# A change to a kernel

A Trainium2 kernel in raw Bass. Each change is traced through the code before it is run; then its result is given, and at the end why.

## The inputs

The reference program's inputs, by name, type and shape:

~~~text
x: float32 [6250, 128]
src: int32 [106250]
dst: int32 [106250]
edge_attr_64: float32 [106250, 64]
edge_weight: float32 [106250]
L0_gnn_W1: float32 [128, 192]
L0_gnn_b1: float32 [128]
L0_gnn_W2: float32 [128, 128]
L0_gnn_b2: float32 [128]
L0_gnn_Wih: float32 [384, 128]
L0_gnn_bih: float32 [384]
L0_gnn_Whh: float32 [384, 128]
L0_gnn_bhh: float32 [384]
L1_gnn_W: float32 [128, 128]
L1_gnn_bias: float32 [128]
L2_gnn_W: float32 [128, 128]
L2_gnn_b: float32 [128]
L2_gnn_prelu_w: float32 [1]
L3_gnn_W1: float32 [128, 256]
L3_gnn_b1: float32 [256]
L3_gnn_W2: float32 [256, 256]
L3_gnn_b2: float32 [256]
L3_gnn_W3: float32 [256, 128]
L3_gnn_b3: float32 [128]
~~~

## The kernel

This version passes the check below. Parts that the changes do not touch are left out, as marked.

~~~python
from contextlib import ExitStack
import concourse.bass as bass
from concourse import mybir
P = 128
N = 6250
E = 106250
FD = 128
ED = 64
HID = 256
NB = (N + P - 1) // P
NP = NB * P
TS = 16
PT = TS // 2
STEPS = -(-E // (P * TS))
T = STEPS * TS
# ... lines 16 to 22 left out
CB = 7
CHUNKS = NB // CB
# ... lines 25 to 28 left out
I32 = mybir.dt.int32
# ... lines 30 to 32 left out
AX = mybir.AxisListType
def free_at_first(eng, *sems):
    for sem in sems:
        eng.sem_inc(sem, 1)
class Chain:
    def __init__(self, eng, sem):
        self.eng, self.sem, self.n = eng, sem, 0
    def step(self, ins):
        self.n += 1
        ins.then_inc(self.sem, 1)
        self.eng.wait_ge(self.sem, self.n)
def wait_apart(eng, sem, value, passed):
    eng.wait_ge(sem, value)
    eng.sem_inc(passed, 1)
def per_row(col, n):
    return col.unsqueeze(2).to_broadcast([col.shape[0], col.shape[1], n])
def per_block(row, k):
    return row.unsqueeze(1).to_broadcast([row.shape[0], k, row.shape[1]])
def build(nc, a, out):
    with ExitStack() as ctx:
        def sb(name, shape, dt=F32, c=ctx):
            return c.enter_context(nc.sbuf_tensor(name, shape, dt))
        phase_sems = []
        def sem(name):
            phase_sems.append(nc.alloc_semaphore(name=name))
            return phase_sems[-1]
# ... lines 59 to 67 left out
        iota_row = sb("iota_row", [P, P])
        ident = sb("ident", [P, P])
        ones = sb("ones", [P, P])
# ... lines 71 to 90 left out
        w1xT = sb("w1xT", [P, FD])
# ... lines 92 to 100 left out
        prelu = biases[:, 3 * FD + 2 * HID:3 * FD + 2 * HID + 1]
# ... lines 102 to 104 left out
        with ExitStack() as c:
# ... lines 106 to 117 left out
            ps_rep = c.enter_context(nc.psum_tensor("ps_rep", [P, 2, 1024], F32))
# ... lines 119 to 122 left out
            with nc.Block() as block:
                @block.sync
                def _(sp):
                    sp.dma_start(rows_i[:], a["dst_rows"]).then_inc(rows_in, 16)
                    sp.dma_start(src_i[:], a["src_cols"]).then_inc(edges_in, 16)
                    sp.dma_start(dst_i[:], a["dst_cols"]).then_inc(edges_in, 16)
                    sp.dma_start(weight[:], a["w_cols"]).then_inc(edges_in, 16)
# ... lines 130 to 132 left out
                    for to, name in loads:
                        sp.dma_start(to[:], a[name]).then_inc(weights_in, 16)
                    sp.wait_ge(edges_in, 48)
                    sp.wait_ge(weights_in, 16 * len(loads))
# ... lines 137 to 141 left out
                def _(dve):
                    chain = Chain(dve, a_dve)
                    nc.vector.memset(ones[:], 1.0).then_inc(ones_done, 1)
# ... lines 145 to 152 left out
                    for q, v in enumerate((lo, hi)):
                        nc.vector.tensor_tensor(diag[:, q], per_block(ident[:], TR // P), per_row(v[:], P),
                                                ALU.mult).then_inc(diags_done, 1)
# ... lines 156 to 161 left out
                    chain.step(nc.vector.tensor_tensor(span[:], rep[:, 1, 0:T], rep[:, 0, 0:T], ALU.subtract))
                    chain.step(nc.vector.tensor_reduce(span_m[:], span[:], AX.X, ALU.max))
# ... lines 164 to 167 left out
                    chain.step(nc.vector.tensor_scalar(span_m[:], span_m[:], 1.0, None, ALU.add))
# ... lines 169 to 174 left out
                def _(pe):
                    pe.wait_ge(ones_done, 1)
                    pe.wait_ge(diags_done, 2)
                    for q in range(2):
                        for b in range(TR // P):
                            mm = nc.tensor.matmul(ps_rep[:, q, b * P:(b + 1) * P], ones[:], diag[:, q, b, :],
                                                  start=True, stop=True)
                    mm.then_inc(rep_done, 1)
                    pe.wait_ge(weights_in, 16 * 12)
                    nc.tensor.matmul(ps_w[:, 0, 0:3 * FD], w2[:], wihT[:], start=True, stop=True)
                    nc.tensor.matmul(ps_w[:, 1, 0:3 * FD], b2r[:], wihT[:], start=True, stop=True).then_inc(wmul_done, 1)
        with ExitStack() as c:
            src_blk = sb("src_blk", [P, T], F32, c)
            src_row = sb("src_row", [P, T], F32, c)
            dst_blk = sb("dst_blk", [P, T], F32, c)
            dst_row = sb("dst_row", [P, T], F32, c)
            place_i = sb("place_i", [P, T], I32, c)
# ... lines 192 to 209 stand in the diff
                col = sb("col", [P, 1], F32, c2)
                col_i = sb("col_i", [P, 1], I32, c2)
                tile_i = sb("tile_i", [NB, GTR], I32, c2)
                tile_f = sb("tile_f", [NB, GTR], F32, c2)
# ... lines 214 to 220 stand in the diff
                xt_in = sem("xt_in")
# ... lines 222 to 232 stand in the diff
                    @block.sync
                    def _(sp):
                        sp.dma_start(xT[:], a["x_feat"]).then_inc(xt_in, 16)
                        sp.wait_ge(holes_set, 2)
                        sp.dma_start(groups.rearrange("(p t) w -> p (t w)", p=P),
                                     holes[:].rearrange("p t w -> p (t w)")).then_inc(holes_out, 16)
                        sp.wait_ge(holes_out, 16)
                        sp.wait_ge(xt_in, 16)
                    @block.gpsimd
                    def _(pool):
                        nc.gpsimd.memset(holes[:, :, 0], HOLE).then_inc(holes_set, 1)
# ... lines 244 to 257 stand in the diff
                        for idx, blk, row in ((src_i, src_blk, src_row), (dst_i, dst_blk, dst_row)):
                            chain.step(nc.vector.tensor_scalar(before_i[:], idx[:], 7, None, ALU.arith_shift_right))
# ... lines 260 to 266 left out
                        chain.step(nc.vector.tensor_copy(tile_f[:], tile_i[:]))
                        chain.step(nc.vector.tensor_scalar(tri[:], iota_row[:], col[:, 0:1], None, ALU.is_gt))
# ... lines 269 to 275 stand in the diff
                                nc.vector.tensor_tensor(in_blk[:, h], per_block(iota_row[:, 0:NB], TS),
                                                        per_row(src_blk[:, bass.ds(t0, TS)], NB),
                                                        ALU.is_equal).then_inc(blk_ready[h], 1)
                            for h in range(2):
                                t0 = i * (2 * TS) + h * TS
                                dve.wait_ge(blk_counted[h], i + 1)
                                nc.vector.tensor_copy(count[:, bass.ds(t0, TS)],
                                                      ps_cnt[0:NB, h, 0:TS]).then_inc(counts_read[h], 1)
                        for h in range(2):
                            dve.wait_ge(counts_read[h], PSTEPS // 2 + 1)
                        chain.step(nc.vector.tensor_tensor_scan(upto[:], ones_t[:], count[:], 0.0, ALU.mult, ALU.add))
                        chain.step(nc.vector.tensor_scalar(size[:, 0:1], upto[:, T - 1:T], float(P - 1), None, ALU.add))
# ... lines 288 to 293 left out
                        chain.step(nc.vector.tensor_tensor(size[:, 3:4], size[:, 2:3], size[:, 1:2], ALU.add))
                        nc.vector.tensor_scalar(ended[:], tile_f[:], size[:, 3:4], None,
# ... lines 296 to 326 stand in the diff
                            for h in range(2):
                                pe.wait_ge(blk_ready[h], i + 1)
                                pe.wait_ge(counts_read[h], i + 1)
                                for t in range(TS):
                                    mm = nc.tensor.matmul(ps_cnt[0:NB, h, t:t + 1], in_blk[:, h, t, :], ones_b[:],
                                                          start=True, stop=True)
                                mm.then_inc(blk_counted[h], 1)
# ... lines 334 to 336 left out
                        pe.wait_ge(ended_ready, 1)
                        for q in range(2):
# ... lines 339 to 354 stand in the diff
                deg_src = sb("deg_src", [P, 2, PT, P], BF16, c2)
                deg_dst = sb("deg_dst", [P, 2, PT, 2, P], F32, c2)
                blk_src = sb("blk_src", [P, 2, PT, NB], BF16, c2)
                blk_dst = sb("blk_dst", [P, 2, PT, NB], F32, c2)
                deg_t = sb("deg_t", [NB, 3, P], F32, c2)
                deg = sb("deg", [P, 4, NB], F32, c2)
                zero = sb("zero", [P, 2 * P], F32, c2)
                p_sb = sb("p_sb", [P, NB, FD], F32, c2)
                ps_src = c2.enter_context(nc.psum_tensor("ps_src", [P, 512], F32))
# ... lines 364 to 369 stand in the diff
                hots_ready = [sem(f"hots_ready{h}") for h in range(2)]
                hots_used = [sem(f"hots_used{h}") for h in range(2)]
                deg_done, degt_ready, degT_done = sem("deg_done"), sem("degt_ready"), sem("degT_done")
                zero_set, deg_cleared = sem("zero_set"), sem("deg_cleared")
                p_mul, p_read, p_out, root_in, root_out = sem("p_mul"), sem("p_read"), sem("p_out"), sem("root_in"), sem("root_out")
                passed = sem("passed_put")
                PG = [(j, min(4, NB - j)) for j in range(0, NB, 4)]
                with nc.Block() as block:
                    @block.gpsimd
                    def _(pool):
                        with pool.Fori(0, STEPS) as i:
                            for h in range(2):
                                wait_apart(pool, put_ready[h], i * 2 + 2, passed)
                                for t in range(PT):
                                    pool.indirect_dma_start(
                                        groups, bass.IndirectOffsetOnAxis(idx_buf[:, h, t:t + 1].bitcast(U32), 0),
                                        rec_buf[:, h, t, :], None).then_inc(put[h], 16)
                        for h in range(2):
                            pool.wait_ge(put[h], 16 * PT * STEPS)
                    @block.scalar
# ... lines 390 to 395 stand in the diff
                            fill(0, h)
                        with act.Fori(1, STEPS) as i:
                            for h in range(2):
                                act.wait_ge(put[h], i * (16 * PT))
# ... lines 400 to 403 left out
                    def _(sp):
                        sp.wait_ge(p_read, len(PG))
                        sp.dma_start(p_table.rearrange("(b p) f -> p b f", p=P), p_sb[:]).then_inc(p_out, 16)
                        sp.wait_ge(p_out, 16)
# ... lines 408 to 420 stand in the diff
                                nc.vector.tensor_tensor(deg_src[:, h], per_block(iota_row[:], PT),
                                                        per_row(src_row[:, bass.ds(t0, PT)], P),
                                                        ALU.is_equal).then_inc(hots_ready[h], 1)
                                nc.vector.tensor_tensor(blk_src[:, h], per_block(iota_row[:, 0:NB], PT),
                                                        per_row(src_blk[:, bass.ds(t0, PT)], NB),
                                                        ALU.is_equal).then_inc(hots_ready[h], 1)
                                nc.vector.tensor_tensor(blk_dst[:, h], per_block(iota_row[:, 0:NB], PT),
                                                        per_row(dst_blk[:, bass.ds(t0, PT)], NB),
                                                        ALU.is_equal).then_inc(hots_ready[h], 1)
                                nc.vector.tensor_tensor(deg_dst[:, h, :, 0, :], per_block(iota_row[:], PT),
                                                        per_row(dst_row[:, bass.ds(t0, PT)], P),
                                                        ALU.is_equal).then_inc(deg_eq, 1)
                                dve.wait_ge(deg_eq, i * 2 + (h + 1))
# ... lines 434 to 439 stand in the diff
                            "b (q r) -> b q r", r=P)).then_inc(degt_ready, 1)
                        dve.wait_ge(degT_done, 1)
                        chain.step(nc.vector.tensor_copy(indeg[:], ps_deg[:, NB:2 * NB]))
                        chain.step(nc.vector.tensor_scalar(deg[:, 1, :], indeg[:], 1.0, None, ALU.add))
                        chain.step(nc.vector.tensor_tensor(deg[:, 0, :], deg[:, 1, :], ps_deg[:, 0:NB], ALU.add))
                        chain.step(nc.vector.tensor_scalar(deg[:, 2, :], ps_deg[:, 2 * NB:3 * NB], 1.0, None, ALU.add))
# ... lines 446 to 450 left out
                        chain.step(nc.vector.reciprocal(dis2[:], deg[:, 1, :]))
                        chain.step(nc.vector.reciprocal(dis3[:], deg[:, 2, :]))
# ... lines 453 to 470 stand in the diff
                                    nc.tensor.matmul(ps_src[0:NB, 0:P], blk_src[:, h, t, :], deg_src[:, h, t, :],
                                                     start=False, stop=False)
                                    mm = nc.tensor.matmul(ps_dst[0:NB, 0:2 * P], blk_dst[:, h, t, :],
                                                          deg_dst[:, h, t].rearrange("p q r -> p (q r)"),
                                                          start=False, stop=False)
# ... lines 476 to 481 stand in the diff
                        mm.then_inc(degT_done, 1)
        clear_sems()
        x = sb("x", [P, NB, FD])
        acc = sb("acc", [P, 2, NP + W])
        def sparse_pass(name, table, F, idx, local_src, first_src, tiles, TH, win, weights=None, rounds=True,
                        messages=None, loads=()):
            K = F // P
            steps = tiles // (2 * TH)
            with ExitStack() as c:
                ring = sb(f"ring_{name}", [P, 2, TH, F], F32, c)
                idx_buf = sb(f"idx_buf_{name}", [P, 2, TH], I32, c)
                hot = sb(f"hot_{name}", [P, 2, TH, win], F32, c)
                pa = c.enter_context(nc.psum_tensor(f"pa_{name}", [P, 2, max(512, TH * K * win)], F32))
                if messages:
                    edge = sb(f"edge_{name}", [ED + 1, 2, TH * P], F32, c)
                    msg = sb(f"msg_{name}", [P, 2, TH, FD], F32, c)
                    pm = c.enter_context(nc.psum_tensor(f"pm_{name}", [P, 2, TH * FD], F32))
# ... lines 499 to 518 left out
                with nc.Block() as block:
# ... lines 520 to 556 left out
                    if messages:
                        @block.sync
                        def _(sp):
                            for to, what in loads:
                                sp.dma_start(to, what).then_inc(loaded, 16)
                            def a_round(v):
                                with sp.Fori(0, steps) as i:
                                    done = v * steps + i
                                    for h in range(2):
                                        sp.wait_ge(pre_done[h], done + 1)
# ... lines 567 to 569 left out
                            if loads:
                                sp.wait_ge(loaded, 16 * len(loads))
                    @block.tensor
                    def _(pe):
                        free_at_first(pe, *summed)
                        def edge_part(done, h):
                            pe.wait_ge(edge_in[h], done * 16 + 16)
                            pe.wait_ge(pre_done[h], done + 1)
                            for t in range(TH):
                                mm = nc.tensor.matmul(pm[:, h, t * FD:(t + 1) * FD], edge[:, h, t * P:(t + 1) * P],
                                                      w1eT[:], start=True, stop=True)
                            mm.then_inc(edge_mul[h], 1)
                        def sum_part(done, h):
# ... lines 583 to 588 left out
                            rows = msg if messages else ring
                            for t in range(TH):
                                for k in range(K):
                                    at = (t * K + k) * win
                                    mm = nc.tensor.matmul(pa[:, h, at:at + win], rows[:, h, t, k * P:(k + 1) * P],
                                                          hot[:, h, t, :], start=True, stop=True)
                            mm.then_inc(summed[h], 1)
# ... lines 596 to 612 left out
                    def _(dve):
                        free_at_first(dve, *added, *(pre_done if messages else []))
                        setup = 0
                        if rounds:
                            nc.vector.tensor_scalar(local[:], local0[:], float(W), None, ALU.add).then_inc(round_set, 1)
                            nc.vector.tensor_scalar(first[:], first0[:], float(-W), None, ALU.add).then_inc(round_set, 1)
# ... lines 619 to 622 left out
                        def a_round(v):
# ... lines 624 to 632 left out
                            def one_hots(i, h):
                                done = v * steps + i
                                t0 = i * (2 * TH) + h * TH
# ... lines 636 to 642 left out
                                nc.vector.tensor_tensor(hot[:, h], hot[:, h],
                                                        per_row(weights[:, bass.ds(t0, TH)], win),
                                                        ALU.mult).then_inc(hot_ready[h], 1)
                            def message_sum(i, h):
# ... lines 647 to 649 left out
                                nc.vector.tensor_tensor(msg[:, h].rearrange("p t f -> p (t f)"), pm[:, h],
                                                        ring[:, h].rearrange("p t f -> p (t f)"),
                                                        ALU.add).then_inc(pre_done[h], 1)
                            def add_sums(i, h):
                                done = v * steps + i
                                t0 = i * (2 * TH) + h * TH
# ... lines 656 to 659 left out
                                for t in range(TH):
                                    to = acc[:, 0:K, bass.ds(ats[t], win)]
                                    add = nc.vector.tensor_tensor(
                                        to, to, pa[:, h, t * K * win:(t + 1) * K * win].rearrange(
                                            "p (k n) -> p k n", k=K), ALU.add)
                                    if t < TH - 1:
                                        add.then_inc(add_chain, 1)
                                        dve.wait_ge(add_chain, done * (2 * (TH - 1)) + (h * (TH - 1) + t + 1))
                                    else:
                                        add.then_inc(added[h], 1)
                            if messages:
# ... lines 671 to 674 left out
                                with dve.Fori(1, steps) as i:
# ... lines 676 to 682 left out
                            else:
                                with dve.Fori(0, steps) as i:
# ... lines 685 to 687 left out
                                        add_sums(i, h)
                        loops(dve, a_round)
        def dense(name, F, weights, kind, dis_in, bias, dis_out, table, last=False, xT=None):
# ... lines 691 to 697 stand in the diff
                po = c.enter_context(nc.psum_tensor(f"po_{name}", [P, nbuf, CB * F if kind != "gru" else 512], F32))
                pt = c.enter_context(nc.psum_tensor(f"pt_{name}", [P, 2, 512], F32))
                conv_done, conv_read, d_dve = sem(f"conv_done_{name}"), sem(f"conv_read_{name}"), sem(f"d_dve_{name}")
# ... lines 701 to 707 stand in the diff
                        for ch in range(CHUNKS):
                            for b in range(CB):
                                j = ch * CB + b
                                s = slice(j * P, (j + 1) * P)
                                if kind == "gru":
                                    n = ch * CB + b
                                    if n >= 2:
                                        pe.wait_ge(conv_read, n - 1)
                                    o = po[:, n % 2, :]
                                    for cols, terms in (
                                            (slice(0, 2 * FD), [(xT[:, s], whhT[:, 0:2 * FD]),
                                                                (acc[:, 0, s], wcT[:, 0:2 * FD])]),
                                            (slice(2 * FD, 3 * FD), [(acc[:, 0, s], wcT[:, 2 * FD:])]),
                                            (slice(3 * FD, 4 * FD), [(xT[:, s], whhT[:, 2 * FD:])])):
                                        nc.tensor.matmul(o[:, cols], ones[0:1, :], gru_bias[:, cols],
                                                         start=True, stop=False)
                                        for q, (node_part, w) in enumerate(terms):
                                            mm = nc.tensor.matmul(o[:, cols], node_part, w, start=False,
                                                                  stop=(q == len(terms) - 1))
                                    mm.then_inc(conv_done, 1)
                                else:
                                    if ch and b == 0:
                                        pe.wait_ge(conv_read, ch)
                                    for q, (w, k) in enumerate(weights):
                                        mm = nc.tensor.matmul(po[:, 0, b * F:(b + 1) * F], acc[:, k, s], w,
                                                              start=(q == 0), stop=(q == len(weights) - 1))
                            if kind != "gru":
                                mm.then_inc(conv_done, 1)
                            if not last:
                                pe.wait_ge(rows_ready, ch + 1)
                                for q, (k, b0, n) in enumerate(TP):
                                    m = ch * len(TP) + q
                                    if m >= 2:
# ... lines 741 to 747 stand in the diff
                        n_in = 0
                        for ch in range(CHUNKS):
                            def ask(fn):
                                nonlocal n_in
                                n_in += 1
                                act.wait_ge(act_in, n_in)
                                fn().then_inc(act_out, 1)
                            if kind == "gru":
# ... lines 756 to 762 stand in the diff
                                    act.wait_ge(turned, ch * len(TP) + q + 1)
                                    nc.scalar.copy(acc[:, k, (ch * CB + b0) * P:(ch * CB + b0 + n) * P],
                                                   pt[:, (ch * len(TP) + q) % 2, 0:n * P]).then_inc(turned_read, 1)
                    @block.sync
                    def _(sp):
                        for ch in range(CHUNKS):
# ... lines 769 to 775 stand in the diff
                                             x[:, js, :]).then_inc(rows_out, 16)
                            else:
                                full = N // P
                                sp.dma_start(out[ch * CB * P:full * P, :].rearrange("(b p) f -> p b f", p=P),
                                             x[:, ch * CB:full, :]).then_inc(rows_out, 16)
                                sp.dma_start(out[full * P:N, :], x[0:N - full * P, full, :]).then_inc(rows_out, 16)
                        sp.wait_ge(rows_out, 16 * (CHUNKS + last))
                    @block.vector
                    def _(dve):
                        chain = Chain(dve, d_dve)
                        n_ask = 0
                        def ask(ins):
                            nonlocal n_ask
                            n_ask += 1
                            ins.then_inc(act_in, 1)
                            dve.wait_ge(act_out, n_ask)
                        V = nc.vector
# ... lines 793 to 801 stand in the diff
                                for b in range(CB):
                                    n = ch * CB + b
                                    dve.wait_ge(conv_done, n + 1)
                                    V.scalar_tensor_tensor(out=t1[:, b, :], in0=bv[:], scalar=indeg[:, n:n + 1],
                                                           in1=po[:, n % 2, :], op0=ALU.mult, op1=ALU.add
                                                           ).then_inc(conv_read, 1)
                                dve.wait_ge(conv_read, (ch + 1) * CB)
                                r, z, i_n, h_n = (t1[:, :, q * FD:(q + 1) * FD] for q in range(4))
                                n_ask += 1
                                chain.step(V.tensor_copy(small[:, 0, :], dis_out[:, js]))
                                V.tensor_copy(small[:, 1, :], dis_out[:, js]).then_inc(act_in, 1)
                                dve.wait_ge(act_out, n_ask)
                                chain.step(V.tensor_tensor(h_n, h_n, r, ALU.mult))
                                ask(V.tensor_tensor(i_n, i_n, h_n, ALU.add))
# ... lines 816 to 851 stand in the diff
            sparse_pass("l0", p_table, FD, src_i, local, first_i, T, 8, W, messages=a["edge_feat"],
                        loads=[(xT2[:], a["x_feat"]), (x[:], a["x_nodes"])])
            gb = sb("gb", [1, 3 * FD], F32, c)
            again_in, gb_done = sem("again_in"), sem("gb_done")
            with nc.Block() as block:
                @block.sync
                def _(sp):
                    sp.dma_start(gru_bias[:, 0:3 * FD], a["bih"]).then_inc(again_in, 16)
                    sp.dma_start(gb[:], a["bhh"]).then_inc(again_in, 16)
                    sp.wait_ge(again_in, 32)
                @block.vector
                def _(dve):
                    dve.wait_ge(again_in, 32)
                    nc.vector.tensor_tensor(gru_bias[:, 0:2 * FD], gru_bias[:, 0:2 * FD], gb[:, 0:2 * FD],
                                            ALU.add).then_inc(gb_done, 1)
                    nc.vector.tensor_copy(gru_bias[:, 3 * FD:], gb[:, 2 * FD:]).then_inc(gb_done, 1)
                    dve.wait_ge(gb_done, 2)
            dense("l0", FD, None, "gru", None, None, dis1, tables[0], xT=xT2)
        with ExitStack() as c:
            rec_rows = sb("rec_rows", [P, GTR // P, P, 2], F32, c)
            ps_g = c.enter_context(nc.psum_tensor("ps_g", [P, 2, 1024], F32))
            rec_in, rec_turned, rec_read = sem("rec_in"), sem("rec_turned"), sem("rec_read")
            with nc.Block() as block:
                @block.sync
                def _(sp):
                    sp.dma_start(rec_rows[:].rearrange("p b e w -> p b (e w)"),
                                 groups.rearrange("(b p e) w -> p b (e w)", p=P, e=P)).then_inc(rec_in, 16)
                @block.tensor
                def _(pe):
                    pe.wait_ge(rec_in, 16)
                    for q in range(2):
                        for b in range(GTR // P):
                            mm = nc.tensor.transpose(ps_g[:, q, b * P:(b + 1) * P], rec_rows[:, b, :, q], ident[:])
                        mm.then_inc(rec_turned, 1)
# ... lines 886 to 952 left out
~~~

## The check

Each version is built for the chip and then run in the instruction-level simulator with its race detector on. The run must end, and the outputs must be finite and agree with the reference within bounds. A version can fail by a data race, a semaphore race, a deadlock, NaN or inf, wrong values, a read of memory that it has not written, or a refusal by the build. The simulator fills memory that was never written with NaN and refuses most reads of bytes that still belong to an earlier tile.

## Change 1, to the kernel above

~~~diff
--- before.py
+++ after.py
@@ -192,18 +192,15 @@
             record = sb("record", [P, T, 2], F32, c)
             xT = sb("xT", [P, NP], F32, c)
             before_i = sb("before_i", [P, T], I32, c)
+            tri_b = sb("tri_b", [P, P], BF16, c)
+            in_blk = sb("in_blk", [P, 2, TS, NB], BF16, c)
+            pre = sb("pre", [NB, T], F32, c)
             with ExitStack() as c2:
                 tri = sb("tri", [P, P], F32, c2)
-                tri_b = sb("tri_b", [P, P], BF16, c2)
                 ones_b = sb("ones_b", [P, 1], BF16, c2)
                 holes = sb("holes", [P, GTR, 2], F32, c2)
-                in_blk = sb("in_blk", [P, 2, TS, NB], BF16, c2)
-                spread = sb("spread", [NB, 2, PT, NB], F32, c2)
-                picked = sb("picked", [P, 2, PT, NB], F32, c2)
-                place = sb("place", [P, T], F32, c2)
                 count = sb("count", [NB, T], F32, c2)
                 upto = sb("upto", [NB, T], F32, c2)
-                pre = sb("pre", [NB, T], F32, c2)
                 ones_t = sb("ones_t", [NB, T], F32, c2)
                 size = sb("size", [NB, 4], F32, c2)
                 size_i = sb("size_i", [NB, 3], I32, c2)
@@ -214,7 +211,6 @@
                 ended = sb("ended", [NB, GTR], F32, c2)
                 g_first = sb("g_first", [1, GTR], F32, c2)
                 ps_cnt = c2.enter_context(nc.psum_tensor("ps_cnt", [P, 2, 512], F32))
-                ps_pos = c2.enter_context(nc.psum_tensor("ps_pos", [P, 2, 512], F32))
                 ps_map = c2.enter_context(nc.psum_tensor("ps_map", [P, 2, 512], F32))
                 ps_base = c2.enter_context(nc.psum_tensor("ps_base", [P, 512], F32))
                 b_dve, holes_out, holes_set, b_iota = sem("b_dve"), sem("holes_out"), sem("holes_set"), sem("b_iota")
@@ -222,11 +218,6 @@
                 blk_ready = [sem(f"blk_ready{h}") for h in range(2)]
                 blk_counted = [sem(f"blk_counted{h}") for h in range(2)]
                 counts_read = [sem(f"counts_read{h}") for h in range(2)]
-                place_ready = [sem(f"place_ready{h}") for h in range(2)]
-                place_mul = [sem(f"place_mul{h}") for h in range(2)]
-                place_read = [sem(f"place_read{h}") for h in range(2)]
-                pick_done, pre_ready = sem("pick_done"), sem("pre_ready")
-                spread_ready = [sem(f"spread_ready{h}") for h in range(2)]
                 size_ready, base_done, ended_ready, map_done = sem("size_ready"), sem("base_done"), sem("ended_ready"), sem("map_done")
                 PSTEPS = T // TS
                 with nc.Block() as block:
@@ -244,14 +235,6 @@
                         nc.gpsimd.memset(holes[:, :, 1], 0.0).then_inc(holes_set, 1)
                         nc.gpsimd.iota(tile_i[:], [[P, GTR]], base=0, channel_multiplier=0).then_inc(b_iota, 1)
                         nc.gpsimd.iota(col_i[:], [[1, 1]], base=0, channel_multiplier=1).then_inc(b_iota, 1)
-                        free_at_first(pool, *place_mul)
-                        pool.wait_ge(pre_ready, 1)
-                        with pool.Fori(0, PSTEPS) as i:
-                            for h in range(2):
-                                pool.wait_ge(place_mul[h], i + 1)
-                                nc.gpsimd.tensor_tensor(spread[:, h], per_block(ident[0:NB, 0:NB], PT),
-                                                        per_row(pre[:, bass.ds(i * TS + h * PT, PT)], NB),
-                                                        ALU.mult).then_inc(spread_ready[h], 1)
                     @block.vector
                     def _(dve):
                         chain = Chain(dve, b_dve)
@@ -269,7 +252,7 @@
                         chain.step(nc.vector.tensor_copy(tri_b[:], tri[:]))
                         chain.step(nc.vector.memset(ones_b[:], 1.0))
                         chain.step(nc.vector.memset(ones_t[:], 1.0))
-                        free_at_first(dve, *counts_read, *place_read)
+                        free_at_first(dve, *counts_read)
                         with dve.Fori(0, PSTEPS // 2) as i:
                             for h in range(2):
                                 t0 = i * (2 * TS) + h * TS
@@ -296,31 +279,12 @@
                                                 ALU.is_ge).then_inc(ended_ready, 1)
                         chain.step(nc.vector.tensor_tensor(pre[:], upto[:], count[:], ALU.subtract))
                         chain.step(nc.vector.tensor_scalar(pre[:], pre[:], size[:, 2:3], None, ALU.add))
-                        dve.sem_inc(pre_ready, 1)
                         dve.wait_ge(map_done, 1)
                         for q in range(2):
                             chain.step(nc.vector.tensor_scalar(g_first[:, q * (GTR // 2):(q + 1) * (GTR // 2)],
                                                                ps_map[0:1, q, 0:GTR // 2], float(NB - 1), float(P),
                                                                ALU.min, ALU.mult))
                         chain.step(nc.vector.tensor_copy(g_first_i[:], g_first[:]))
-                        with dve.Fori(0, PSTEPS) as i:
-                            for h in range(2):
-                                t0 = i * TS + h * PT
-                                nc.vector.tensor_tensor(in_blk[:, h, 0:PT], per_block(iota_row[:, 0:NB], PT),
-                                                        per_row(src_blk[:, bass.ds(t0, PT)], NB),
-                                                        ALU.is_equal).then_inc(place_ready[h], 1)
-                            for h in range(2):
-                                t0 = i * TS + h * PT
-                                dve.wait_ge(place_mul[h], i + 2)
-                                nc.vector.tensor_tensor(picked[:, h], in_blk[:, h, 0:PT],
-                                                        ps_pos[:, h, 0:PT * NB].rearrange("p (t b) -> p t b", b=NB),
-                                                        ALU.mult).then_inc(pick_done, 1)
-                                dve.wait_ge(pick_done, i * 2 + (h + 1))
-                                nc.vector.tensor_reduce(place[:, bass.ds(t0, PT)], picked[:, h], AX.X,
-                                                        ALU.add).then_inc(place_read[h], 1)
-                        for h in range(2):
-                            dve.wait_ge(place_read[h], PSTEPS + 1)
-                        chain.step(nc.vector.tensor_copy(place_i[:], place[:]))
                     @block.tensor
                     def _(pe):
                         with pe.Fori(0, PSTEPS // 2) as i:
@@ -339,16 +303,6 @@
                             mm = nc.tensor.matmul(ps_map[:, q, 0:GTR // 2], ones[0:NB, :],
                                                   ended[:, q * (GTR // 2):(q + 1) * (GTR // 2)], start=True, stop=True)
                         mm.then_inc(map_done, 1)
-                        with pe.Fori(0, PSTEPS) as i:
-                            for h in range(2):
-                                pe.wait_ge(place_ready[h], i + 1)
-                                pe.wait_ge(spread_ready[h], i + 1)
-                                pe.wait_ge(place_read[h], i + 1)
-                                nc.tensor.matmul(ps_pos[:, h, 0:PT * NB], tri_b[:],
-                                                 in_blk[:, h, 0:PT].rearrange("p t b -> p (t b)"), start=True, stop=False)
-                                nc.tensor.matmul(ps_pos[:, h, 0:PT * NB], ones[0:NB, :],
-                                                 spread[:, h].rearrange("p t b -> p (t b)"), start=False,
-                                                 stop=True).then_inc(place_mul[h], 1)
             with ExitStack() as c2:
                 idx_buf = sb("idx_buf", [P, 2, PT], I32, c2)
                 rec_buf = sb("rec_buf", [P, 2, PT, 2], F32, c2)
@@ -364,6 +318,13 @@
                 ps_dst = c2.enter_context(nc.psum_tensor("ps_dst", [P, 512], F32))
                 ps_deg = c2.enter_context(nc.psum_tensor("ps_deg", [P, 512], F32))
                 ps_p = c2.enter_context(nc.psum_tensor("ps_p", [P, 2, 512], F32))
+                spread = sb("spread", [NB, 2, PT, NB], F32, c2)
+                picked = sb("picked", [P, 2, PT, NB], F32, c2)
+                ps_pos = c2.enter_context(nc.psum_tensor("ps_pos", [P, 2, 512], F32))
+                place_ready = [sem(f"place_ready{h}") for h in range(2)]
+                place_mul = [sem(f"place_mul{h}") for h in range(2)]
+                place_read = [sem(f"place_read{h}") for h in range(2)]
+                pick_done = sem("pick_done")
                 put = [sem(f"put{h}") for h in range(2)]
                 put_ready = [sem(f"put_ready{h}") for h in range(2)]
                 c_dve, c_pe, deg_eq = sem("c_dve"), sem("c_pe"), sem("deg_eq")
@@ -390,6 +351,7 @@
                     def _(act):
                         def fill(i, h):
                             t0 = i * TS + h * PT
+                            act.wait_ge(place_read[h], i + 2)
                             nc.scalar.copy(idx_buf[:, h, :], place_i[:, bass.ds(t0, PT)]).then_inc(put_ready[h], 1)
                             nc.scalar.copy(rec_buf[:, h], record[:, bass.ds(t0, PT), :]).then_inc(put_ready[h], 1)
                         for h in range(2):
@@ -408,13 +370,27 @@
                     @block.vector
                     def _(dve):
                         chain = Chain(dve, c_dve)
-                        for q, (j, n) in enumerate(PG):
-                            dve.wait_ge(p_mul, q + 1)
-                            nc.vector.tensor_copy(p_sb[:, j:j + n, :], ps_p[:, q % 2, 0:n * FD].rearrange(
-                                "p (b f) -> p b f", f=FD)).then_inc(p_read, 1)
+                        free_at_first(dve, *place_read)
                         nc.vector.memset(zero[:], 0.0).then_inc(zero_set, 1)
                         dve.wait_ge(zero_set, 1)
                         with dve.Fori(0, STEPS) as i:
+                            for h in range(2):
+                                t0 = i * TS + h * PT
+                                nc.vector.tensor_tensor(in_blk[:, h, 0:PT], per_block(iota_row[:, 0:NB], PT),
+                                                        per_row(src_blk[:, bass.ds(t0, PT)], NB),
+                                                        ALU.is_equal).then_inc(place_ready[h], 1)
+                                nc.vector.tensor_tensor(spread[:, h], per_block(ident[0:NB, 0:NB], PT),
+                                                        per_row(pre[:, bass.ds(t0, PT)], NB),
+                                                        ALU.mult).then_inc(place_ready[h], 1)
+                            for h in range(2):
+                                t0 = i * TS + h * PT
+                                dve.wait_ge(place_mul[h], i + 1)
+                                nc.vector.tensor_tensor(picked[:, h], in_blk[:, h, 0:PT],
+                                                        ps_pos[:, h, 0:PT * NB].rearrange("p (t b) -> p t b", b=NB),
+                                                        ALU.mult).then_inc(pick_done, 1)
+                                dve.wait_ge(pick_done, i * 2 + (h + 1))
+                                nc.vector.tensor_reduce(place_i[:, bass.ds(t0, PT)], picked[:, h], AX.X,
+                                                        ALU.add).then_inc(place_read[h], 1)
                             for h in range(2):
                                 t0 = i * TS + h * PT
                                 dve.wait_ge(hots_used[h], i + 1)
@@ -434,6 +410,10 @@
                                 nc.vector.tensor_tensor(deg_dst[:, h, :, 1, :], deg_dst[:, h, :, 0, :],
                                                         per_row(weight[:, bass.ds(t0, PT)], P),
                                                         ALU.mult).then_inc(hots_ready[h], 1)
+                        for q, (j, n) in enumerate(PG):
+                            dve.wait_ge(p_mul, q + 1)
+                            nc.vector.tensor_copy(p_sb[:, j:j + n, :], ps_p[:, q % 2, 0:n * FD].rearrange(
+                                "p (b f) -> p b f", f=FD)).then_inc(p_read, 1)
                         dve.wait_ge(deg_done, 1)
                         nc.vector.tensor_copy(deg_t[:, 0, :], ps_src[0:NB, 0:P]).then_inc(degt_ready, 1)
                         nc.vector.tensor_copy(deg_t[:, 1:3, :], ps_dst[0:NB, 0:2 * P].rearrange(
@@ -453,18 +433,19 @@
                         chain.step(nc.vector.tensor_tensor(dis3[:], dis3[:], deg[:, 3, :], ALU.mult))
                     @block.tensor
                     def _(pe):
-                        for q, (j, n) in enumerate(PG):
-                            if q >= 2:
-                                pe.wait_ge(p_read, q - 1)
-                            for b in range(n):
-                                mm = nc.tensor.matmul(ps_p[:, q % 2, b * FD:(b + 1) * FD],
-                                                      xT[:, (j + b) * P:(j + b + 1) * P], w1xT[:], start=True, stop=True)
-                            mm.then_inc(p_mul, 1)
                         free_at_first(pe, *hots_used)
                         pe.wait_ge(zero_set, 1)
                         nc.tensor.matmul(ps_src[0:NB, 0:P], zero[:, 0:NB], zero[:, 0:P], start=True, stop=False)
                         nc.tensor.matmul(ps_dst[0:NB, 0:2 * P], zero[:, 0:NB], zero[:], start=True, stop=False)
                         with pe.Fori(0, STEPS) as i:
+                            for h in range(2):
+                                pe.wait_ge(place_ready[h], i * 2 + 2)
+                                pe.wait_ge(place_read[h], i + 1)
+                                nc.tensor.matmul(ps_pos[:, h, 0:PT * NB], tri_b[:],
+                                                 in_blk[:, h, 0:PT].rearrange("p t b -> p (t b)"), start=True, stop=False)
+                                nc.tensor.matmul(ps_pos[:, h, 0:PT * NB], ones[0:NB, :],
+                                                 spread[:, h].rearrange("p t b -> p (t b)"), start=False,
+                                                 stop=True).then_inc(place_mul[h], 1)
                             for h in range(2):
                                 pe.wait_ge(hots_ready[h], i * 4 + 4)
                                 for t in range(PT):
@@ -476,6 +457,13 @@
                                 mm.then_inc(hots_used[h], 1)
                         nc.tensor.matmul(ps_src[0:NB, 0:P], zero[:, 0:NB], zero[:, 0:P], start=False, stop=True)
                         nc.tensor.matmul(ps_dst[0:NB, 0:2 * P], zero[:, 0:NB], zero[:], start=False, stop=True).then_inc(deg_done, 1)
+                        for q, (j, n) in enumerate(PG):
+                            if q >= 2:
+                                pe.wait_ge(p_read, q - 1)
+                            for b in range(n):
+                                mm = nc.tensor.matmul(ps_p[:, q % 2, b * FD:(b + 1) * FD],
+                                                      xT[:, (j + b) * P:(j + b + 1) * P], w1xT[:], start=True, stop=True)
+                            mm.then_inc(p_mul, 1)
                         pe.wait_ge(degt_ready, 2)
                         for q in range(3):
                             mm = nc.tensor.transpose(ps_deg[:, q * NB:(q + 1) * NB], deg_t[:, q, :], ident[0:NB, 0:NB])
@@ -691,7 +679,7 @@
             Kn = F // P
             with ExitStack() as c:
                 width = 4 * FD if kind == "gru" else F
-                y = sb(f"y_{name}", [P, CB, F], F32, c)
+                y2 = sb(f"y_{name}", [P, 2, CB, F], F32, c)
                 t1 = sb(f"t1_{name}", [P, CB, width], F32, c)
                 small = sb(f"small_{name}", [P, 4, CB], F32, c)
                 nbuf = 2 if kind == "gru" else 1
@@ -701,7 +689,6 @@
                 act_in, act_out, rows_ready = sem(f"act_in_{name}"), sem(f"act_out_{name}"), sem(f"rows_ready_{name}")
                 rows_out, turned, turned_read = sem(f"rows_out_{name}"), sem(f"turned_{name}"), sem(f"turned_read_{name}")
                 TP = [(k, q, min(4, CB - q)) for k in range(Kn) for q in range(0, CB, 4)]
-                rows = y if not last else None
                 with nc.Block() as block:
                     @block.tensor
                     def _(pe):
@@ -741,7 +728,7 @@
                                         pe.wait_ge(turned_read, m - 1)
                                     for b in range(n):
                                         mm = nc.tensor.transpose(pt[:, m % 2, b * P:(b + 1) * P],
-                                                                 y[:, b0 + b, k * P:(k + 1) * P], ident[:])
+                                                                 y2[:, ch % 2, b0 + b, k * P:(k + 1) * P], ident[:])
                                     mm.then_inc(turned, 1)
                     @block.scalar
                     def _(act):
@@ -756,7 +743,7 @@
                                 ask(lambda: nc.scalar.activation(t1[:, :, 0:2 * FD], t1[:, :, 0:2 * FD], ACT.Sigmoid))
                                 ask(lambda: nc.scalar.activation(t1[:, :, 2 * FD:3 * FD], t1[:, :, 2 * FD:3 * FD], ACT.Tanh))
                             if kind != "hidden":
-                                ask(lambda: nc.scalar.activation(t1[:, :, 0:FD], y[:], ACT.Square))
+                                ask(lambda: nc.scalar.activation(t1[:, :, 0:FD], y2[:, ch % 2], ACT.Square))
                                 ask(lambda: nc.scalar.activation(small[:, 2, :], small[:, 1, :], ACT.Sqrt))
                             if not last:
                                 for q, (k, b0, n) in enumerate(TP):
@@ -769,7 +756,7 @@
                             js = slice(ch * CB, (ch + 1) * CB)
                             sp.wait_ge(rows_ready, ch + 1)
                             if not last:
-                                sp.dma_start(table.rearrange("(b p) f -> p b f", p=P)[:, js, :], y[:]
+                                sp.dma_start(table.rearrange("(b p) f -> p b f", p=P)[:, js, :], y2[:, ch % 2]
                                              ).then_inc(rows_out, 16)
                             elif ch < CHUNKS - 1:
                                 sp.dma_start(out[ch * CB * P:(ch + 1) * CB * P, :].rearrange("(b p) f -> p b f", p=P),
@@ -793,9 +780,10 @@
                         for ch in range(CHUNKS):
                             js = slice(ch * CB, (ch + 1) * CB)
                             xc = x[:, js, :]
-                            if ch and not last:
-                                dve.wait_ge(rows_out, 16 * ch)
-                                dve.wait_ge(turned, ch * len(TP))
+                            y = y2[:, ch % 2]
+                            if ch >= 2 and not last:
+                                dve.wait_ge(rows_out, 16 * (ch - 1))
+                                dve.wait_ge(turned, (ch - 1) * len(TP))
                             if ch and last:
                                 dve.wait_ge(rows_ready, ch)
                             if kind == "gru":
@@ -816,36 +804,36 @@
                                 chain.step(V.tensor_tensor(h_n, xc, i_n, ALU.subtract))
                                 chain.step(V.tensor_tensor(h_n, h_n, z, ALU.mult))
                                 chain.step(V.tensor_tensor(h_n, h_n, i_n, ALU.add))
-                                chain.step(V.tensor_tensor(y[:], h_n, xc, ALU.add))
+                                chain.step(V.tensor_tensor(y, h_n, xc, ALU.add))
                             else:
                                 dve.wait_ge(conv_done, ch + 1)
-                                V.tensor_tensor(y[:], po[:, 0, :].rearrange("p (b f) -> p b f", f=F),
+                                V.tensor_tensor(y, po[:, 0, :].rearrange("p (b f) -> p b f", f=F),
                                                 per_row(dis_in[:, js], F), ALU.mult).then_inc(conv_read, 1)
                                 dve.wait_ge(conv_read, ch + 1)
-                                chain.step(V.tensor_tensor(y[:], y[:], per_block(bias, CB), ALU.add))
+                                chain.step(V.tensor_tensor(y, y, per_block(bias, CB), ALU.add))
                                 if kind in ("relu", "hidden"):
-                                    chain.step(V.tensor_scalar(y[:], y[:], 0.0, None, ALU.max))
+                                    chain.step(V.tensor_scalar(y, y, 0.0, None, ALU.max))
                                 if kind == "prelu":
-                                    chain.step(V.tensor_scalar(t1[:], y[:], 0.0, prelu, ALU.min, ALU.mult))
-                                    chain.step(V.scalar_tensor_tensor(out=y[:], in0=y[:], scalar=0.0, in1=t1[:],
+                                    chain.step(V.tensor_scalar(t1[:], y, 0.0, prelu, ALU.min, ALU.mult))
+                                    chain.step(V.scalar_tensor_tensor(out=y, in0=y, scalar=0.0, in1=t1[:],
                                                                       op0=ALU.max, op1=ALU.add))
                                 if kind != "hidden":
-                                    chain.step(V.tensor_tensor(y[:], y[:], xc, ALU.add))
+                                    chain.step(V.tensor_tensor(y, y, xc, ALU.add))
                             if kind != "hidden":
                                 s_sum, s_var, s_root, s_inv = (small[:, q, :] for q in range(4))
-                                chain.step(V.tensor_reduce(s_sum, y[:], AX.X, ALU.add))
+                                chain.step(V.tensor_reduce(s_sum, y, AX.X, ALU.add))
                                 chain.step(V.tensor_scalar(s_sum, s_sum, 1.0 / FD, None, ALU.mult))
-                                ask(V.tensor_tensor(y[:], y[:], per_row(s_sum, FD), ALU.subtract))
+                                ask(V.tensor_tensor(y, y, per_row(s_sum, FD), ALU.subtract))
                                 chain.step(V.tensor_reduce(s_var, t1[:, :, 0:FD], AX.X, ALU.add))
                                 ask(V.tensor_scalar(s_var, s_var, 1.0 / FD, EPS, ALU.mult, ALU.add))
                                 chain.step(V.reciprocal(s_inv, s_root))
-                                norm = V.tensor_tensor(xc, y[:], per_row(s_inv, FD), ALU.mult)
+                                norm = V.tensor_tensor(xc, y, per_row(s_inv, FD), ALU.mult)
                                 if last:
                                     norm.then_inc(rows_ready, 1)
                                 else:
                                     chain.step(norm)
                             if not last:
-                                V.tensor_tensor(y[:], y[:] if kind == "hidden" else xc, per_row(dis_out[:, js], F),
+                                V.tensor_tensor(y, y if kind == "hidden" else xc, per_row(dis_out[:, js], F),
                                                 ALU.mult).then_inc(rows_ready, 1)
         with ExitStack() as c:
             xT2 = sb("xT2", [P, NP], F32, c)
~~~

### Trace

1. Hunks in order.
- SBUF and PSUM: `tri_b`, `in_blk`, `pre` move from `c2` to `c`; `spread`, `picked` and `ps_pos` move to the second `c2`; `place` goes.
- Semaphores: `place_ready`, `place_mul`, `place_read`, `pick_done` move; `pre_ready`, `spread_ready` go.
- First block: the placement loops on pool, dve and pe go.
- Second block: `fill` waits on `place_read[h]`; dve and pe run placement inside the `STEPS` loop; `place_i` is written by the reduce; the `PG` product moves after the loop on both engines.
- `dense`: `y` becomes two slots `y2[:, ch % 2]`, and the slot waits start at `ch >= 2`, one chunk looser.

2. Sizes. STEPS = ceil(106250 / 2048) = 52, T = 832, PT = 8, NB = 49, and PSTEPS = 52 equals STEPS, so the moved loop has the same trips. `PT * NB` = 392 fp32, within one 512 bank. PSUM in the second `c2`: `ps_src` 1, `ps_dst` 1, `ps_deg` 1, `ps_p` 2, `ps_pos` 2, which is 7 banks of 8. Extra SBUF there is 256 + 3136 + 3328 + 3136 + 3136 = 12992 bytes per partition. `y2` adds 3584 bytes at F = 128 and 7168 at 256. The full totals cannot be formed from the printed lines.

3. Does everything moved have a writer before its first read? `tri_b` is written by `chain.step(nc.vector.tensor_copy(tri_b[:], tri[:]))` in the first block; `pre` by two chained steps there. Both now live in `c`, so the second `c2` cannot be laid over them. `in_blk[:, h, 0:PT]` is rewritten by dve before each matmul. `place` has no printed user left.

4. Removed first-block waits: `pre_ready` was pool's only reason to wait, and its loop goes too. `free_at_first(dve, *counts_read)` still feeds the counting loop. `free_at_first(pool, *place_mul)` goes, and dve's wait falls from `i + 2` to `i + 1` to match.

5. Placement at i = 0, h = 0. Dve's free increment makes `place_read` 1. Two DVE ops bring `place_ready` to 2; pe waits 0 * 2 + 2 = 2 and `place_read` 1. The second matmul makes `place_mul` 1, and dve waits 1. The reduce makes `place_read` 2; `fill(0, h)` waits 2. At i = 25: `place_ready` 52, `place_read` 26 before the matmul, `place_mul` 26, act waits 27. At i = 51: 104, 52, 52, and 53. All counts agree.

6. Can a buffer be overwritten early in that loop? Dve writes `in_blk` and `spread` at trip i after waiting `place_mul[h]` >= i in trip i - 1, carried by the later of two matmuls; the TensorE page says matmuls complete in program order. `picked` is rewritten after `place_mul` i + 1, which pe raised only after `place_read` i + 1, so the old reduce had finished. The same wait orders the PSUM read of `ps_pos` with pe's next write; h selects a bank of its own.

7. Does the open accumulation in `ps_src` and `ps_dst` suffer from `start=True` on `ps_pos`? The PSUM page limits the clear to the output's own bank, and these are other tensors in other banks. The addition with `start=False` still joins two matmuls of the same 392 columns.

8. Operands. `tensor_reduce` now writes int32 `place_i` from fp32 `picked`. Each row sums one nonzero integer place among 49 terms, well below 2^24, and VectorE computes in fp32, so the value is exact. Whether the builder objects to an integer output of an add reduce, the Trainium skill does not say. `spread` on VectorE takes two SBUF inputs both starting at partition 0.

9. Could the merged loop hang? Dve trip i needs pe's placement part of trip i; pe reaches it after the one-hot matmuls of trip i - 1, whose `hots_ready` 4i dve already raised. Act and pool only consume. Afterwards pe issues `deg_done`, then products with `p_read` q - 1; dve copies each after `p_mul` q + 1, then waits `deg_done`. No cycle appears. Lines 400 to 403 are left out, so the end of act's loop is not visible.

10. `dense`, readers of a slot. At ch = 2 dve is about to write slot 0, last read by chunk 0's transposes, its DMA, and ACT's Square. The Square is closed by `act_out`. The transposes are closed by `dve.wait_ge(turned, (ch - 1) * len(TP))`, in TensorE order.

11. The DMA remains: `dve.wait_ge(rows_out, 16 * (ch - 1))`. At ch = 2 this asks for 16, meaning chunk 0's store. Which stores can be out by then? SP runs `sp.wait_ge(rows_ready, ch + 1)` and then `sp.dma_start(... y2[:, ch % 2]).then_inc(rows_out, 16)`, with no wait on `rows_out` until after its chunk loop. Dve raises `rows_ready` to 1 after chunk 0, computes chunk 1 with no wait on `rows_out` (`ch >= 2` is false), and raises it to 2. SP may then issue store 1 while store 0 is still unfinished.

12. Both stores increment the same `rows_out`. The DMA page says a store's 16 comes from separate engines finishing independently, that completion is not FIFO per issuing engine, and that a wait for an earlier DMA can pass on increments of a later one sharing its semaphore. So `rows_out` >= 16 can be met by, for instance, 12 from store 0 and 4 from store 1. Dve would then write slot 0 under store 0's reads.

13. Does anything else order store 1 after store 0? The old code waited 16 * ch before chunk ch wrote `y`, so the next `rows_ready`, hence the next store, came after all earlier stores had landed. That wait is now one chunk short. `turned` tracks only pe. At ch = 6 the wait asks 80 with stores 4 and 5 possibly both out: the same ambiguity. Chunk computation may be long enough that store 0 normally finishes first, but no semaphore says so.

14. Contrast with other counted DMA waits: `edges_in` 48 and `put[h]` at i * 128 wait for every increment issued so far, so no later transfer can supply part of the count. Here the threshold lies below the total outstanding.

15. Weighing. The placement move counts correctly and its riskiest access, pe overwriting `ps_pos`, is closed by `pe.wait_ge(place_read[h], i + 1)`. The integer reduce leaves a small chance of a build refusal. The firm fault is the `rows_out` wait in every non-last `dense`, first in the GRU layer at ch = 2, which increments of two different stores can meet. Forecast: the race detector reports a semaphore race there; the data race on `y2` is its consequence, and values would likely still be right on an ordinary schedule.

Verdict before the run: it fails with a semaphore race (chance of passing: 14 in 100).

### Result

The version was refused by the build.

~~~text
ValueError: Not accumulating in float32! This might be a precision bug. Fix or silence `with nc.allow_low_precision(reason=...):`
  line 938, in kernel: build(nc, aps, out)
  line 370, in build: @block.vector
  line 392, in _: nc.vector.tensor_reduce(place_i[:, bass.ds(t0, PT)], picked[:, h], AX.X,
~~~

## Trying a fix

Step 8 left this refusal open: `nc.vector.tensor_reduce(place_i...)` sums fp32 `picked` straight into int32, hence "Not accumulating in float32!". The removed code reduced into fp32 `place` and converted afterwards. The repair is to supply an fp32 result, then a `tensor_copy` that raises `place_read[h]`. With two `pick_done` increments per half, its waits become `i * 4 + 2 * h + 1` and `+ 2`. Of the printed reduces, only this one writes an integer tile. Steps 11 to 13 found a second fault that the refusal hid: stores 0 and 1 can together supply the 16 that dve awaits on `rows_out`. SP is made to wait `16 * ch` before store `ch`, so each store's increments follow all earlier ones; both `y2` slots stay.

~~~diff
--- before.py
+++ after.py
@@ -321,4 +321,5 @@
                 spread = sb("spread", [NB, 2, PT, NB], F32, c2)
                 picked = sb("picked", [P, 2, PT, NB], F32, c2)
+                place = sb("place", [P, 2, PT], F32, c2)
                 ps_pos = c2.enter_context(nc.psum_tensor("ps_pos", [P, 2, 512], F32))
                 place_ready = [sem(f"place_ready{h}") for h in range(2)]
@@ -389,7 +390,10 @@
                                                         ps_pos[:, h, 0:PT * NB].rearrange("p (t b) -> p t b", b=NB),
                                                         ALU.mult).then_inc(pick_done, 1)
-                                dve.wait_ge(pick_done, i * 2 + (h + 1))
-                                nc.vector.tensor_reduce(place_i[:, bass.ds(t0, PT)], picked[:, h], AX.X,
-                                                        ALU.add).then_inc(place_read[h], 1)
+                                dve.wait_ge(pick_done, i * 4 + (2 * h + 1))
+                                nc.vector.tensor_reduce(place[:, h, :], picked[:, h], AX.X,
+                                                        ALU.add).then_inc(pick_done, 1)
+                                dve.wait_ge(pick_done, i * 4 + (2 * h + 2))
+                                nc.vector.tensor_copy(place_i[:, bass.ds(t0, PT)],
+                                                      place[:, h, :]).then_inc(place_read[h], 1)
                             for h in range(2):
                                 t0 = i * TS + h * PT
@@ -757,4 +761,6 @@
                             sp.wait_ge(rows_ready, ch + 1)
                             if not last:
+                                if ch:
+                                    sp.wait_ge(rows_out, 16 * ch)
                                 sp.dma_start(table.rearrange("(b p) f -> p b f", p=P)[:, js, :], y2[:, ch % 2]
                                              ).then_inc(rows_out, 16)
~~~

The reduce now accumulates in fp32 and the copy converts exact integers. `pick_done` rises by four per trip, and `place_read` still rises once per half. `place` adds 64 bytes per partition; its next write follows `place_mul`, which follows the old copy's `place_read`. SP's new wait counts every store issued so far, so no later store can fill it. The remaining risk is the unseen SBUF total with `y2`, or a fault in left-out lines; a pass is likely. Chance of passing: 80 in 100.

The patched version passed the check.

The pass confirms that an fp32 reduce with a separate cast clears the refusal; the patched version was not run on a chip. The patch cures that fault. No run tested the `rows_out` wait alone, and it gives up two stores in flight together. The try says "only this one writes an integer tile", which the printed lines do not settle: the declaration of `span_m`, the output of a max reduce, is left out.

## Why change 1 failed

The message supplies the deciding rule: this add reduction has to accumulate in float32 unless it stands under `nc.allow_low_precision`. An F32 input does not meet it, since the output is what counts here. Before the change `place = sb("place", [P, T], F32, c2)` took the sum, and `chain.step(nc.vector.tensor_copy(place_i[:], place[:]))`, which accumulates nothing, made the integers.

On a chip. The build refuses this version, so no program exists and nothing reaches a chip.

The trace in hindsight. Step 8 reached the line and left the question open. It argued that the value is exact, which answers wrong values and not a check on dtype. Step 15 then ranked this as "a small chance of a build refusal" below the semaphore race. The forecast named the wrong failure, since a refusal comes before anything runs.

The printed text held a hint but not the rule: the check counts a refusal by the build as a failure without naming this one, and the removed lines reduce into an F32 `place` and cast with a separate `tensor_copy`.

Steps 11 to 13 argue a second fault, one `rows_out` fed by two outstanding stores. Under the printed lines the argument holds: store 1's increments are ordered neither after dve's wait for 16 nor after all of store 0's, because nothing orders them across engines. No run reported it. The failing version never reached the simulator, and the patched version already had the added wait.

The counts in steps 2 and 5 hold on a recount. Step 4 is loose where it calls `pre_ready` pool's only reason to wait, since the removed loop also had `pool.wait_ge(place_mul[h], i + 1)`; as that loop goes too, nothing follows from it.

To carry over. Where a change gives an add reduction an output that is not float32, as when it takes in the cast that followed, the build may refuse it unless it stands under `nc.allow_low_precision`. That the sum is exact does not answer this check.
